# A change to a kernel

A Trainium2 kernel in raw Bass for eight cores. Each change is traced through the code before it is run; then its result is given, and at the end why.

## The inputs

From the reference program:

~~~python
kernel_name = 'mk_vit_tower_postln_d1_tok_img256_r4_b70ae5'
~~~

The reference program's inputs, by name, type and shape, before any split over the cores:

~~~text
x: float32 [128, 64, 64, 3]
L0_tok_fc0_w: float32 [3, 32]
L0_tok_fc0_b: float32 [32]
L0_tok_sw0: float32 [32, 32, 20, 20]
L0_tok_cw0: float32 [32, 32]
L0_tok_cb0: float32 [32]
L0_tok_sw1: float32 [32, 32, 20, 20]
L0_tok_cw1: float32 [32, 32]
L0_tok_cb1: float32 [32]
L0_tok_sw2: float32 [32, 32, 20, 20]
L0_tok_cw2: float32 [32, 32]
L0_tok_cb2: float32 [32]
L0_tok_sw3: float32 [32, 32, 20, 20]
L0_tok_cw3: float32 [32, 32]
L0_tok_cb3: float32 [32]
L0_tok_fc1_w: float32 [32, 64]
L0_tok_fc1_b: float32 [64]
L0_tok_fc2_w: float32 [64, 1]
L0_tok_fc2_b: float32 [1]
L0_attn_Wk: float32 [64, 64]
L0_attn_Wv: float32 [64, 64]
L0_attn_Wr: float32 [64, 64]
L0_attn_Wo: float32 [64, 64]
L0_attn_Wk_ffn: float32 [64, 256]
L0_attn_Wv_ffn: float32 [256, 64]
L0_attn_Wr_ffn: float32 [64, 64]
L0_attn_g1: float32 [64]
L0_attn_b1: float32 [64]
L0_attn_g2: float32 [64]
L0_attn_b2: float32 [64]
L0_attn_spatial_decay: float32 [64]
L0_attn_spatial_first: float32 [64]
L0_ffn_W1: float32 [64, 256]
L0_ffn_b1: float32 [256]
L0_ffn_Wg: float32 [256, 8]
L0_ffn_bg: float32 [8]
L0_ffn_Wd: float32 [8, 256, 64]
L0_ffn_bd: float32 [8, 64]
~~~

## The kernel

This version passes the check below. Parts that the changes do not touch are left out, as marked.

~~~python
from contextlib import ExitStack
import numpy as np
import concourse.bass as bass
from concourse import mybir
F32 = mybir.dt.float32
ALU = mybir.AluOpType
ACT = mybir.ActivationFunctionType
AX = mybir.AxisListType
B, HW, CH, MODES, LAYERS = 128, 64, 32, 20, 4
G = 16
CORES = B // G
PAIRS, QUADS = G // 2, G // 4
J = 4
OCTS = PAIRS // J
OCT = 2 * HW * HW
KR = 2 * MODES
HID, E = 256, 8
T64, CT = HW, HW
TOK, TILES = G * HW // 2, G * HW // 128
TAIL_W = (("ident", 128), ("wk", 128), ("wv", 128), ("wr", 128), ("wo", 128), ("wr_f", 128), ("wk_f", 2 * HID), ("w1", 2 * HID),
          ("wv_f", 2 * CT), ("wg", 2 * E), ("wd", 2 * E * CT), ("b1m", 2), ("bd", TOK), ("bg", TILES * E), ("rank", TILES * E),
          ("g1", 1), ("b1", 1), ("g2", 1), ("b2", 1), ("decay", 1), ("first", 1), ("eps", 1))
TAIL_WORDS = sum(words for name, words in TAIL_W)
NEG = -1e38
FC2_COLS = 15 + 32
FC = 128 + FC2_COLS
W_MODES = list(range(0, MODES, 2)) + list(range(1, MODES, 2))
def dft_tables():
    k, n = np.arange(MODES), np.arange(HW)
    ang = 2 * np.pi * np.outer(n, k) / HW
    cos, sin = np.cos(ang) / 8, np.sin(ang) / 8
    over_w = np.zeros((J, HW // 2, 2, 2, MODES // 2, 2, 2))
    over_h = np.zeros((2, HW, 4 * KR))
    h6 = over_h.reshape(2, HW, 2, 2, MODES, 2)
    back_h = np.zeros((128, 2, HW))
    rows = back_h[:2 * KR].reshape(2, 4, 2, 5, 2, HW)
    back_w = np.zeros((128, 2, HW))
    twice = np.where(k == 0, 1.0, 2.0)[:, None]
    for i in range(2):
        h6[i, :, 0, 0, :, i], h6[i, :, 0, 1, :, i] = cos, -sin
        h6[i, :, 1, 0, :, i], h6[i, :, 1, 1, :, i] = sin, cos
        rows[0, :, i, :, i], rows[1, :, i, :, i] = cos.T.reshape(4, 5, HW), -sin.T.reshape(4, 5, HW)
        back_w[KR * i:KR * i + KR, i] = np.concatenate([(twice * cos.T)[W_MODES], (-twice * sin.T)[W_MODES]])
    for i in range(J):
        for odd in range(2):
            over_w[i, :, odd, 0, :, i // 2, i % 2], over_w[i, :, odd, 1, :, i // 2, i % 2] = cos[:32, odd::2], -sin[:32, odd::2]
    return {"t_over_w": over_w.reshape(128, J * KR), "t_over_h": over_h.reshape(128, 4 * KR), "t_back_h": back_h.reshape(128, 128),
            "t_back_w": back_w.reshape(128, 128),
            "t_quads": np.repeat(np.eye(4), CH, axis=0)}
def build(nc, t, out):
    with ExitStack() as ctx:
        def sem(name):
            return ctx.enter_context(nc.semaphore(name))
        MODE_WORDS = CH // 2 * KR * G + 2 * 5 * MODES * CH
        fc0_w = ctx.enter_context(nc.sbuf_tensor("fc0_parts", [128, 256], F32))[:, :]
        WORDS = 53208 - 256 - MODE_WORDS
        arena = ctx.enter_context(nc.sbuf_tensor("arena", [128, WORDS], F32))
        with nc.sbuf_tensor("modes", [128, MODE_WORDS], F32) as modes:
            pass
        parts = ctx.enter_context(nc.sbuf_tensor("parts", [128, MODE_WORDS], F32))
        ps = ctx.enter_context(nc.psum_tensor("ps", [128, 8, 512], F32))
        top = [0]
        def take(n):
            top[0] += n
            assert top[0] <= WORDS, top
            return arena[:, top[0] - n:top[0]]
        over_w, over_h, back_h, back_w = take(J * KR), take(4 * KR), take(128), take(128)
        cwb = take(129)
        cw, cb = cwb[:, 0:128], cwb[:, 128:129]
        biases = take(3)
        fc0_b, fc1_b, fc2_b = (biases[:, i:i + 1] for i in range(3))
        x = take(OCTS * OCT)
        TW = 4096
        T = [take(TW), take(TW)]
        F2 = T[0]
        gel = [T[0][:, 1024 * i:1024 * i + 1024] for i in range(4)]
        Xt = take(3 * 1280 + 256)
        Z = arena[:, top[0] - 8192:top[0]]
        xin = [Z[:, 4096 * o:4096 * o + 4096] for o in range(OCTS)]
        VR = 2 * KR
        VROWS = 104 * CH
        Y = modes[:, 0:CH // 2 * KR * G]
        V = [Y[:, i * VROWS:(i + 1) * VROWS] for i in range(2)]
        SW = 5 * 8 * CH
        stage = take(SW)
        stage_last = Y[:, 2 * VROWS:2 * VROWS + SW]
        SF = 5 * MODES * CH
        S = modes[:, MODE_WORDS - 2 * SF:MODE_WORDS - SF]
        Sn = modes[:, MODE_WORDS - SF:MODE_WORDS]
        W = [take(8 * 128) for a in range(5)] + [Y[:, a * 1024:(a + 1) * 1024] for a in range(5)]
        W_ALL = arena[:, top[0] - 5 * 1024:top[0]]
        fc0_raw, fc_raw = modes[:, MODE_WORDS - 256:MODE_WORDS], S[:, 0:FC]
        ht = S[:, 512:1024]
        fc2_w = fc_raw[:, 128:FC]
        fc1_w = fc_raw[:, 0:128]
        x0_parts = [parts[:, i:i + 512] for i in (8192, 8704, 9216, 9728, 7168, 7680)]
        halves = [modes[:, MODE_WORDS - 2 * SF + 1024 * i:MODE_WORDS - 2 * SF + 1024 * i + 1024] for i in range(6)]
        SIDE = 2 * VROWS + SW
        ch, cl = ([parts[:, i + 512 * k:i + 512 * k + 512] for i in (SIDE, SIDE + 1024, 2 * VROWS)] for k in range(2))
        cw_hi, cw_lo = parts[:, SIDE + 2048:SIDE + 2176], parts[:, SIDE + 2176:SIDE + 2304]
        quads = take(4)
# ... lines 102 to 104 left out
        X_PIECES = [(0, 1024 * i, 1024 * i + 1024) for i in range(4)] + [(1, 0, 2048), (1, 2048, 3072), (1, 3072, 4096)]
        NCONST = 4
        consts, biases_loaded, quads_loaded, layer_w = (sem(n) for n in ("consts", "biases_loaded", "quads_loaded", "layer_w"))
        gated = sem("gated")
        xin_loaded = [sem(f"xin_loaded{i}") for i in range(len(X_PIECES))]
        fc0_loaded, fc0_cut, fc0_split, fc0_ps, x_dve = (sem(n) for n in ("fc0_loaded", "fc0_cut", "fc0_split", "fc0_ps", "x_dve"))
        xin_zeroed, idle_ready, xch_sb, xch_dve, xcl_sb, xcl_pool = (
            sem(n) for n in ("xin_zeroed", "idle_ready", "xch_sb", "xch_dve", "xcl_sb", "xcl_pool"))
        x_ready = sem("x_ready")
        halves_sb, halves_dve, t_sb, y_ps, y_sb = (sem(n) for n in ("halves_sb", "halves_dve", "t_sb", "y_ps", "y_sb"))
        f2_ps, f2_sb, xt_sb = sem("f2_ps"), sem("f2_sb"), sem("xt_sb")
        staged, w_spread, a_spread = [sem(f"staged{i}") for i in range(3)], sem("w_spread"), sem("a_spread")
        mix_ps, s_sb, sn_sb = sem("mix_ps"), sem("s_sb"), sem("sn_sb")
        v_loaded = [sem(f"v_loaded{i}") for i in range(4)]
        z_ps, z_dve, z_act, o_ps = sem("z_ps"), sem("z_dve"), sem("z_act"), sem("o_ps")
        cwh_sb, cw_sb, ch_dve, ch_sb, cl_sb, mixed = (sem(n) for n in ("cwh_sb", "cw_sb", "ch_dve", "ch_sb", "cl_sb", "mixed"))
        fc_loaded = sem("fc_loaded")
        fc1_ps, g_sb, fc2_ps, ht_sb = (sem(n) for n in ("fc1_ps", "g_sb", "fc2_ps", "ht_sb"))
        tp_ps = sem("tp_ps")
        tail_loaded, stored, dve_step, var_in, std_in = (sem(n) for n in ("tail_loaded", "stored", "dve_step", "var_in", "std_in"))
        ln_in, hT_sb, kvr_ps, y_in, wo_ps = sem("ln_in"), sem("hT_sb"), sem("kvr_ps"), sem("y_in"), sem("wo_ps")
        kf_ps, r2_ps, relu_sb, kk_sb, vf_ps = sem("kf_ps"), sem("r2_ps"), sem("relu_sb"), sem("kk_sb"), sem("vf_ps")
        w1_ps, hid_sb, hid_lo_sb, wd_split, lg_ps = (sem(n) for n in ("w1_ps", "hid_sb", "hid_lo_sb", "wd_split", "lg_ps"))
        prod_sb, ex_ps, gates_in, gT_ps, gT_sb = sem("prod_sb"), sem("ex_ps"), sem("gates_in"), sem("gT_ps"), sem("gT_sb")
        bd_ps, bd_sb, v_in, sig_sb, scan_in = sem("bd_ps"), sem("bd_sb"), sem("v_in"), sem("sig_sb"), sem("scan_in")
        top_in, past_in, p_in, exp_sb, logits_in = sem("top_in"), sem("past_in"), sem("p_in"), sem("exp_sb"), sem("logits_in")
        centred, summed, prod_act = sem("centred"), sem("summed"), sem("prod_act")
        pool_y, x1_in, hx_in, out_ready = sem("pool_y"), sem("x1_in"), sem("hx_in"), sem("out_ready")
        block = ctx.enter_context(nc.Block())
        def bank(i):
            return ps[:, i, :]
        Y_RING, F2_RING, S_RING, Z_RING = (2, 3, 6, 7), (4, 5, 1, 7), (0, 2, 3, 6), (2, 3, 1)
        OUT_RING = (4, 5, 6, 7, 0)
        AHEAD = len(OUT_RING)
        HID_RING, EX_RING, TP_BANKS = (0, 1, 2, 4), (3, 5, 6), ((0, 7), (6, 0), (6, 0))
        WARM_FIRST = 4
        WARM = (3, 1, 11, 3, 1, 4, 1, 1)
        FC1_PAIRS, FC2_BANK = (6, 4, 0), 2
        def fc_block(n):
            return G * (n % 2) + n // 2
        def fc_x(n):
            return x[own(n), 512 * fc_block(n // 2):512 * fc_block(n // 2) + 512]
        def own(n):
            return slice(64 * (n % 2), 64 * (n % 2) + 64)
        def r(ap):
            return ap.bitcast(mybir.dt.float32r)
        def bank8(i):
            return ps[:, i, :].rearrange("p (h w) -> p h w", h=8)
        def x_piece(c):
            o, c0 = divmod(512 * c, 4096)
            return [i for i, (a, b0, b1) in enumerate(X_PIECES) if a == o and b0 <= c0 < b1][0]
        def load_x(eng, pieces):
            for i in pieces:
                o, c0, c1 = X_PIECES[i]
                if o == 0 or c0 >= 512 * (X0_PARTS[8] - 8):
                    src = t["x"][o, :, c0:c1].rearrange("(o p) f -> o p f", o=1)
                    eng.dma_start(xin[o][:, c0:c1], src.to_broadcast([4, 32, c1 - c0])).then_inc(xin_loaded[i], 16)
                else:
                    eng.wait_ge(xin_zeroed, i - 3)
                    eng.dma_start(xin[1][0:32, c0:c1], t["x"][1, :, c0:c1]).then_inc(xin_loaded[i], 16)
        def xcols(c, i):
            o, k = divmod(c, 8)
            return x[:, o * OCT:(o + 1) * OCT].rearrange("p (h i w) -> p i h w", h=HW, i=2)[:, i, 8 * k:8 * k + 8, :]
        SP_V = 5
        NEAR_SPREADS = 2
        ACT_SPREADS = {7: 4, 12: 6}
        POOL_SPREADS = {n: i + 1 for i, n in enumerate(n for n in range(15) if n not in ACT_SPREADS)}
# ... lines 172 to 174 left out
        def x0_part(c):
            return x0_parts[c % 4 if c < 8 else 4 + X0_PARTS.index(c) - 8]
        def fc0_bank(p, i):
            return ((2 * p + 2) % 8 if p < FC0_FIRST else (0, 4)[p % 2]) + i
        def x0_done(p):
            return 3 * (p + 1) // 2 if p % 2 else 3 * p // 2 + 2
        def fc0_products(c):
            return 2 * FC0_ORDER.index(c) + 2
        def x_rows(l, u, hh):
            if l:
                return (l - 1) * 32 + 24 + 16 * (u // 2) + 8 * (hh + 1)
            b = 8 * (u // 2) + 4 * hh
            return x0_done(max(FC0_ORDER.index(c) for c in range(b, b + 4)))
        def half_sums(eng, ops, l, q, done):
            e, u, hh, odd = l * 16 + q, q // 4, q // 2 % 2, q % 2
            if e >= 6:
                eng.wait_ge(t_sb, e - 5)
            eng.wait_ge(x_ready, x_rows(l, u, hh))
            src = x[:, u // 2 * OCT:(u // 2 + 1) * OCT].rearrange(
                "p (h i v w) -> p i v h w", h=HW, i=2, v=2)[:, u % 2, :, 32 * hh:32 * hh + 32, :]
            ops.tensor_tensor(halves[e % 6].rearrange("p (h w) -> p h w", w=32), src[:, 0], src[:, 1],
                              ALU.subtract if odd else ALU.add).then_inc(done, 1)
        def spread(n, by_act=False):
            tt, a = divmod(n, 5)
            Q = 4 if tt < 2 else 2
            dst = W[n % 10].rearrange("p (m q f) -> p m q f", m=8, q=4)[:, :, 0:Q]
            src = (stage, stage, stage_last)[tt][:, a * 256:(a + 1) * 256].rearrange("p (m o f) -> p m o f", m=8, o=1)
            if by_act:
                for q in range(Q):
                    nc.scalar.activation(dst[:, :, q], src[:, :, 0], ACT.Identity,
                                         scale=quads[:, q:q + 1]).then_inc(a_spread, 1)
                return
            own = quads[:, 0:Q].rearrange("p (o q u) -> p o q u", o=1, u=1)
            nc.gpsimd.tensor_tensor(dst, src.to_broadcast([128, 8, Q, CH]), own.to_broadcast([128, 8, Q, CH]),
                                    ALU.mult).then_inc(w_spread, 1)
        def z_step(n):
            qd, k = divmod(n, 8)
            dst = Z[0:VR, :].rearrange("p (h r o) -> p o r h", h=HW, r=J)[:, :, qd % 2::2]
            return dst[:, 4 * k:4 * k + 4], bank(Z_RING[n % 3])[0:VR, :].rearrange("p (o r h) -> p o r h", o=4, r=2)
        def load_v(eng, l, first, gate):
            eng.wait_ge(s_sb, l * 15 + 15)
            gate(l, 0)
            for qd in range(QUADS):
                if qd >= 2:
                    eng.wait_ge(z_ps, l * 32 + 8 * (qd - 1))
                    gate(l, qd - 1)
                for n in range(SP_V) if first else range(SP_V, 8):
                    i, kr, rr = n // 4, n // 2 % 2, n % 2
                    if qd == 0 and kr and rr:
                        eng.wait_ge(sn_sb, l * 15 + 15)
                    p0 = 8 * (kr ^ rr) + 4 * (qd // 2) + 2 * i + qd % 2
                    src = (Sn if kr and rr else S)[p0:p0 + 113:16, :].rearrange("p (a f) -> p a f", a=5)
                    c0 = (2 * i + rr) * MODES * CH
                    eng.dma_start(V[qd % 2][KR * kr:KR * kr + KR, c0:c0 + MODES * CH],
                                  src).then_inc(v_loaded[2 * (1 - first) + qd % 2], 16)
        tail_w = W_ALL[:, 0:TAIL_WORDS]
        c0, cut = 0, {}
        for name, words in TAIL_W:
            cut[name] = tail_w[:, c0:c0 + words]
            c0 += words
        bufs = [x[:, TOK * i:TOK * i + TOK] for i in range(2 * G)]
        (dev, hT, decay_t, v_sb, r_sb, top_now, carry_e, new_e, past_e, now_e,
         past_p, now_v, den, x1, hx, r2_sb, vf_sb, moe, res) = bufs[:19]
        kk, hid = x[:, 19 * TOK:23 * TOK], x[:, 23 * TOK:27 * TOK]
        o_all, q_all, p_all = (x[:, 27 * TOK + (TOK + 8) * i:27 * TOK + (TOK + 8) * i + TOK + 1] for i in range(3))
        hid_hi, hid_lo, wd_hi, wd_lo = (parts[:, i:i + n] for i, n in ((0, 2048), (2048, 2048), (4096, 1024), (5120, 1024)))
        PROD, POOL_SUMS = (E + 1) * CT, TILES - 2
        ACT_PRODUCTS = (3, 6)
# ... lines 243 to 245 left out
        bn, mv, rstd = stats[0][:, 0:6 * TILES], stats[1][:, 0:2 * TILES], stats[2][:, 0:TILES]
        lg, gate, pmax, psum_e = stats[3], stats[4], stats[5][:, 0:TILES], stats[6][:, 0:TILES]
        spare, exps = stats[7], stats[8]
        gT = Z[:, PROD * TILES + 640:PROD * TILES + 768]
        def starts(ap):
            return ap.rearrange("p (q t) -> p q t", t=T64)[:, :, 0:1]
        def by_row(ap):
            return ap.rearrange("p (m h) -> p h m", h=4)
        def by_tile(ap):
            return ap.rearrange("p (h m) -> p h m", h=4)
        def part(ap, h):
            return ap[:, 128 * h:128 * h + 128]
        def products(n):
            acts = len([m for m in ACT_PRODUCTS if m <= n])
            return (prod_act, acts) if n in ACT_PRODUCTS else (prod_sb, n + 1 - acts)
        def gated_tile(n):
            return 2 * (n % 4) + n // 4
        def tail_tensor(pe):
            mm = nc.tensor.matmul
            def keep_warm(n):
                for _ in range(n):
                    mm(bank(3), cut["ident"], cut["wd"][:, 0:TOK], start=True, stop=True)
            def turn(i, src):
                for h in range(4):
                    pe.wait_ge(ln_in, 2 * i + h // 2 + 1)
                    ins = nc.tensor.transpose(part(bank(TP_BANKS[i][h // 2]), h % 2), part(src, h), cut["ident"])
                    if h % 2:
                        ins.then_inc(tp_ps, 1)
            def hidden(w, filled):
                for i in range(2):
                    for m in range(2):
                        c = HID * i + 128 * m
                        mm(bank(HID_RING[2 * i + m]), cut[w][:, c:c + 128], hT, start=True, stop=True).then_inc(filled, 1)
            pe.wait_ge(tail_loaded, 16)
            keep_warm(WARM[0])
# ... lines 281 to 283 left out
            for b, w in ((1, "wk"), (2, "wv"), (4, "wr")):
                mm(bank(b), cut[w], hT, start=True, stop=True).then_inc(kvr_ps, 1)
            keep_warm(WARM[2])
            pe.wait_ge(y_in, 1)
            for h in range(4):
                mm(part(bank(5), h), by_row(past_p)[:, h], cut["wo"], start=True, stop=True).then_inc(wo_ps, 1)
            keep_warm(WARM[3])
            turn(1, dev)
# ... lines 292 to 294 left out
            for h in range(4):
                mm(part(bank(7), h), part(hT, h), cut["wr_f"], start=True, stop=True).then_inc(r2_ps, 1)
            for i in range(2):
                pe.wait_ge(kk_sb, 2 * i + 2)
# ... lines 299 to 320 left out
            for n in range(TILES):
# ... lines 322 to 333 left out
                if n == 1:
                    pe.wait_ge(gates_in, 1)
                    nc.tensor.transpose(bank(0)[0:64, 0:128], gate, cut["ident"]).then_inc(gT_ps, 1)
                    mm(bank(1), cut["ident"], dev, start=True, stop=False)
                    pe.wait_ge(gT_sb, 1)
                    mm(bank(1), gT[0:64, :], cut["bd"][0:64, :], start=False, stop=True).then_inc(bd_ps, 1)
        def tail_scalar(act):
            tables = [0]
            def table(f):
                nc.scalar.activation(spare[:, tables[0]:tables[0] + 1], cut["eps"], f)
                tables[0] += 1
            def norm(i):
                act.wait_ge(var_in, i + 1)
                nc.scalar.activation(rstd, mv.rearrange("p (k s) -> p k s", s=2)[:, :, 1], ACT.Sqrt,
                                     bias=cut["eps"]).then_inc(std_in, 1)
            def turned(i, dst, gain=1.0, bias=0.0):
                for k in range(2):
                    act.wait_ge(tp_ps, 2 * i + k + 1)
                    src = bank(TP_BANKS[i][k])[:, 0:256].rearrange("p (h m) -> p h m", h=2)
                    nc.scalar.activation(dst[:, 2 * k:2 * k + 2], src, ACT.Identity, scale=gain, bias=bias).then_inc(hT_sb, 1)
            act.wait_ge(tail_loaded, 16)
            table(ACT.Sqrt)
# ... lines 356 to 400 left out
        def tail_gpsimd(pool):
            pool.wait_ge(tail_loaded, 16)
            pool.wait_ge(ht_sb, 1)
            for m in range(2):
                w = slice(TOK * m, TOK * m + TOK)
                nc.gpsimd.tensor_tensor(r(wd_hi[:, w]), cut["wd"][:, w], zero.to_broadcast([128, TOK]),
                                        ALU.add).then_inc(wd_split, 1)
                pool.wait_ge(wd_split, 2 * m + 1)
                nc.gpsimd.tensor_tensor(r(wd_lo[:, w]), cut["wd"][:, w], wd_hi[:, w], ALU.subtract).then_inc(wd_split, 1)
            pool.wait_ge(top_in, 1)
            nc.gpsimd.tensor_tensor(past_e, o_all[:, 0:TOK], top_now, ALU.subtract).then_inc(past_in, 1)
            pool.wait_ge(v_in, 1)
            pool.wait_ge(exp_sb, 3)
            nc.gpsimd.tensor_tensor(now_v, now_e, v_sb, ALU.mult).then_inc(pool_y, 1)
            pool.wait_ge(exp_sb, 4)
            pool.wait_ge(p_in, 1)
            nc.gpsimd.tensor_tensor(past_p, past_e, p_all[:, 0:TOK], ALU.mult).then_inc(pool_y, 1)
            pool.wait_ge(pool_y, 2)
            nc.gpsimd.tensor_tensor(past_p, past_p, now_v, ALU.add).then_inc(pool_y, 1)
            pool.wait_ge(pool_y, 3)
            pool.wait_ge(sig_sb, 1)
            nc.gpsimd.tensor_tensor(past_p, past_p, r_sb, ALU.mult).then_inc(pool_y, 1)
            pool.wait_ge(x1_in, 1)
            nc.gpsimd.tensor_tensor(hx, ht, x1, ALU.add).then_inc(hx_in, 1)
            for n in range(POOL_SUMS):
                k = gated_tile(n)
                pool.wait_ge(*products(n))
                lower, upper = (prod[k][:, c:c + E // 2 * CT] for c in (CT, CT + E // 2 * CT))
                nc.gpsimd.tensor_tensor(lower, lower, upper, ALU.add).then_inc(summed, 1)
        def tail_vector(dve):
            steps, norms = [0], [0]
            def step(ins):
                steps[0] += 1
                ins.then_inc(dve_step, 1)
                dve.wait_ge(dve_step, steps[0])
            tt, stt = nc.vector.tensor_tensor, nc.vector.scalar_tensor_tensor
            reduce = nc.vector.tensor_reduce
            def tile(ap, k):
                return ap[:, CT * k:CT * k + CT]
            def moments(src, k):
                return nc.vector.bn_stats(bn[:, 6 * k:6 * k + 6], tile(src, k))
            def aggregate(k):
                return nc.vector.bn_aggr(mv[:, 2 * k:2 * k + 2], bn[:, 6 * k:6 * k + 6])
            def tiles(ap):
                return ap.rearrange("p (k c) -> p k c", c=CT)
            def normalise(src, dst, done):
                norms[0] += 1
                dve.wait_ge(var_in, norms[0])
                means = mv.rearrange("p (k s) -> p k s", s=2)[:, :, 0:1]
                tt(tiles(dst), tiles(src), means.to_broadcast([128, TILES, CT]), ALU.subtract).then_inc(centred, 1)
                dve.wait_ge(std_in, norms[0])
                step(nc.vector.reciprocal(rstd, rstd))
                dve.wait_ge(centred, norms[0])
                for i in range(2):
                    half, k = dst[:, TOK // 2 * i:TOK // 2 * (i + 1)], slice(TILES // 2 * i, TILES // 2 * (i + 1))
                    scale = rstd[:, k].rearrange("p (k o) -> p k o", o=1).to_broadcast([128, TILES // 2, CT])
                    tt(tiles(half), tiles(half), scale, ALU.mult).then_inc(done, 1)
            def layer_norm(src, dst, done):
                for k in range(TILES):
                    ins = moments(src, k)
                step(ins)
                for k in range(TILES):
                    ins = aggregate(k)
                ins.then_inc(var_in, 1)
                normalise(src, dst, done)
# ... lines 466 to 470 left out
            nc.vector.tensor_scalar(cut["first"], cut["first"], 1.0 / T64, None, ALU.mult)
# ... lines 472 to 482 left out
            step(nc.vector.memset(starts(o_prev), NEG))
            stt(top_now, k_ps, cut["first"], o_prev, ALU.add, ALU.max).then_inc(top_in, 1)
            dve.wait_ge(top_in, 1)
            stt(now_e, k_ps, cut["first"], top_now, ALU.add, ALU.subtract).then_inc(scan_in, 1)
            dve.wait_ge(exp_sb, 2)
            step(nc.vector.tensor_tensor_scan(q_all[:, 1:TOK + 1], carry_e, new_e, 0.0, ALU.mult, ALU.add))
# ... lines 489 to 518 left out
            def te(ap):
                return ap.rearrange("p (k e) -> p k e", e=E)
            def over_e(ap):
                return ap.rearrange("p (k o) -> p k o", o=1).to_broadcast([128, TILES, E])
# ... lines 523 to 532 left out
            step(nc.vector.reciprocal(psum_e, psum_e))
            tt(te(gate), te(gate), over_e(psum_e), ALU.mult).then_inc(gates_in, 1)
            dve.wait_ge(gates_in, 1)
            def product(n):
                k = gated_tile(n)
                dve.wait_ge(ex_ps, n + 1)
                tt(prod[k][:, CT:PROD].rearrange("p (e c) -> p e c", e=E), bank(EX_RING[n % 3]).rearrange("p (e c) -> p e c", e=E),
                   gate[:, E * k:E * k + E].rearrange("p (e o) -> p e o", o=1).to_broadcast([128, E, CT]),
                   ALU.mult).then_inc(prod_sb, 1)
            def expert_sum(n):
                k = gated_tile(n)
                dve.wait_ge(bd_sb, 1)
                if n < POOL_SUMS:
                    dve.wait_ge(summed, n + 1)
                else:
                    dve.wait_ge(*products(n))
                m = 1 + (E // 2 if n < POOL_SUMS else E)
                step(reduce(tile(moe, k), prod[k][:, 0:CT * m].rearrange("p (e c) -> p c e", e=m), AX.X, ALU.add))
                step(moments(moe, k))
                return aggregate(k)
# ... lines 553 to 556 left out
            for n in range(2, TILES):
                if n not in ACT_PRODUCTS:
                    product(n)
                expert_sum(n - 2)
            expert_sum(TILES - 2)
            expert_sum(TILES - 1).then_inc(var_in, 1)
            normalise(moe, res, out_ready)
        @block.gpsimd
        def _(pool):
            def gate(l, i):
                pool.wait_ge(gated, l * 3 + i + 1)
                nc.gpsimd.tensor_tensor(gate_out, zero, zero, ALU.add).then_inc(gated, 1)
            pool.dma_start(biases, t["fc_b"]).then_inc(biases_loaded, 16)
            pool.dma_start(quads, t["t_quads"]).then_inc(quads_loaded, 16)
            nc.gpsimd.memset(zero, 0.0).then_inc(gated, 1)
            pool.wait_ge(gated, 1)
            for c in (c for c in X0_PARTS if c not in DVE_HIGH):
                pool.wait_ge(xin_loaded[x_piece(c)], 16)
                if 4 <= c < 8:
                    pool.wait_ge(fc0_ps, fc0_products(c - 4))
                nc.gpsimd.tensor_tensor(r(x0_part(c)), xin[c // 8][:, 512 * (c % 8):512 * (c % 8) + 512],
                                        zero.to_broadcast([128, 512]), ALU.add).then_inc(xch_sb, 1)
            pool.wait_ge(xch_sb, len(X0_PARTS) - len(DVE_HIGH))
            for c in X0_PARTS[8:]:
                hi = x0_part(c)[64:128, :]
                nc.gpsimd.tensor_tensor(r(hi), xin[1][64:128, 512 * (c - 8):512 * (c - 8) + 512], hi,
                                        ALU.subtract).then_inc(xcl_pool, 1)
            pool.wait_ge(xcl_pool, len(X0_PARTS) - 8)
            def fold(l, quarters):
                for q in quarters:
                    half_sums(pool, nc.gpsimd, l, q, halves_sb)
            fold(0, range(0, 16, 2))
            pool.wait_ge(quads_loaded, 16)
            pool.wait_ge(staged[0], 16)
            for n in range(5):
                spread(n)
            for l in range(LAYERS):
                pool.wait_ge(staged[1], l * 16 + 16)
                for n in (5, 6, 8, 9):
                    pool.wait_ge(f2_ps, l * 12 + (9 if n < 7 else 10))
                    spread(n)
                pool.wait_ge(staged[2], l * 16 + 16)
                for n in (10, 11, 13, 14):
                    pool.wait_ge(mix_ps, l * 15 + n - 9)
                    spread(n)
                load_v(pool, l, False, gate)
                if l + 1 < LAYERS:
                    for i, count in enumerate((SP_V, 8 - SP_V)):
                        for k in range(2):
                            pool.wait_ge(v_loaded[2 * i + k], 32 * (l + 1) * count)
                    fold(l + 1, range(6))
                    pool.wait_ge(staged[0], l * 16 + 32)
                    for n in range(NEAR_SPREADS):
                        spread(n)
                    fold(l + 1, range(6, 16))
                    for n in range(NEAR_SPREADS, 5):
                        spread(n)
            pool.wait_ge(gated, 3 * LAYERS + 1)
            tail_gpsimd(pool)
        @block.sync
        def _(sp):
            load_x(sp, range(1))
            sp.dma_start(fc0_raw, t["fc0_w"]).then_inc(fc0_loaded, 16)
            load_x(sp, range(1, 7))
            for dst, name in ((over_w, "t_over_w"), (over_h, "t_over_h"),
                              (back_h, "t_back_h"), (back_w, "t_back_w")):
                sp.dma_start(dst, t[name]).then_inc(consts, 16)
            sp.dma_start(stage, t["sw"][0, 0:128]).then_inc(staged[0], 16)
            sp.wait_ge(w_spread, 5)
            sp.dma_start(stage, t["sw"][0, 128:256]).then_inc(staged[1], 16)
            for l in range(LAYERS):
                sp.wait_ge(x_ready, l * 32 + 24)
                sp.dma_start(cwb, t["cwb"][l]).then_inc(layer_w, 16)
                sp.wait_ge(f2_ps, l * 12 + 12)
                sp.dma_start(stage_last[0:64, :], t["sw"][l, 256:320]).then_inc(staged[2], 16)
                load_v(sp, l, True, lambda l, i: None)
                sp.wait_ge(w_spread, l * 13 + 13)
                if l + 1 < LAYERS:
                    sp.wait_ge(a_spread, l * 6 + 4)
                    sp.dma_start(stage, t["sw"][l + 1, 0:128]).then_inc(staged[0], 16)
                    sp.wait_ge(w_spread, l * 13 + 18)
                    sp.dma_start(stage, t["sw"][l + 1, 128:256]).then_inc(staged[1], 16)
            sp.wait_ge(mix_ps, LAYERS * 15)
            sp.dma_start(tail_w, t["tail_w"]).then_inc(tail_loaded, 16)
            for i, count in enumerate((SP_V, 8 - SP_V)):
                for k in range(2):
                    sp.wait_ge(v_loaded[2 * i + k], 32 * LAYERS * count)
            sp.dma_start(fc_raw, t["fc_w"]).then_inc(fc_loaded, 16)
            for i in range(2):
                c = slice(TOK // 2 * i, TOK // 2 * (i + 1))
                sp.wait_ge(out_ready, i + 1)
                sp.dma_start(out[:, c], res[:, c]).then_inc(stored, 16)
            sp.wait_ge(stored, 32)
        @block.tensor
        def _(pe):
            mm = nc.tensor.matmul
            pe.wait_ge(idle_ready, 1)
            for n in range(WARM_FIRST):
                mm(bank(1), idle[:, 0:128], idle, start=True, stop=True)
            pe.wait_ge(fc0_split, 2)
            def fc0(p):
# ... lines 658 to 666 left out
                for i in range(2):
                    w = slice(128 * i, 128 * i + 128)
                    lhsT, rhs = ((r(fc0_w[:, w]), r(x0_part(c))) if c in X0_PARTS else
                                 (fc0_raw[:, w], xin[1][:, 512 * (c - 8):512 * (c - 8) + 512]))
                    mm(bank(fc0_bank(p, i)), lhsT, rhs, start=True, stop=True).then_inc(fc0_ps, 1)
            for p in range(FC0_FIRST):
                fc0(p)
            for l in range(LAYERS):
# ... lines 675 to 693 left out
                for n in range(12):
                    tt, k = divmod(n, 4)
                    M = 128 if tt < 2 else 64
# ... lines 697 to 700 left out
                    for c in range(4):
                        for ri in range(2):
                            for p in range(0, M, 64):
                                c0 = ((4 * k + c) * 2 + ri) * MODES * G + tt * 128 + p
                                m = mm(bank(F2_RING[n % 4])[p:p + 64, 2 * KR * c:2 * KR * c + 2 * KR], Y[:, c0:c0 + 64],
                                       over_h[:, 2 * KR * ri:2 * KR * ri + 2 * KR], start=ri == 0, stop=ri == 1)
                    m.then_inc(f2_ps, 1)
                for n in range(15):
                    tt, a = divmod(n, 5)
                    P = 128 if tt < 2 else 64
# ... lines 711 to 715 left out
                    if n >= 4:
                        pe.wait_ge(s_sb, l * 15 + n - 3)
                    for b in range(4):
                        for k2 in range(2):
                            c0 = tt * 1280 + (5 * b + a) * 64
                            lhsT = Xt[0:P, c0 + 32 * k2:c0 + 32 * k2 + 32]
                            o = bank(S_RING[n % 4])[32 * b:32 * b + 32, 0:2 * P].rearrange("p (q k o) -> p q k o", k=2, o=CH)
                            c1 = (2 * b + k2) * 128
                            m = mm(o[:, :, k2], lhsT, W[n % 10][0:P, c1:c1 + P], start=True, stop=True)
                    m.then_inc(mix_ps, 1)
                def back_over_h(qd, steps=range(8)):
                    for i, count in enumerate((SP_V, 8 - SP_V)):
                        pe.wait_ge(v_loaded[2 * i + qd % 2], l * 32 * count + 16 * count * (qd // 2 + 1))
                    for k in steps:
                        n = 8 * qd + k
                        if n >= 3:
                            pe.wait_ge(z_dve if n % 2 else z_act, l * 16 + (n - 1) // 2)
                        for c in range(4):
                            m = mm(bank(Z_RING[n % 3])[0:VR, 128 * c:128 * c + 128],
                                   V[qd % 2][0:VR, 4 * k + c:VR * CH:CH], back_h[0:VR, :], start=True, stop=True)
                        m.then_inc(z_ps, 1)
                def channels(n):
                    o = bank(OUT_RING[n % 5])
                    pe.wait_ge(ch_dve if n < 2 else ch_sb, l * 2 + n + 1 if n < 2 else l * 30 + n - 1)
                    mm(o, r(cw_hi), r(ch[n % 3]), start=True, stop=False)
                    mm(o, r(cw_lo), r(ch[n % 3]), start=False, stop=False)
                    pe.wait_ge(cl_sb, l * 32 + n + 1)
                    mm(o, r(cw_hi), r(cl[n % 3]), start=False, stop=False).then_inc(mixed, 1)
                def finish(o):
                    pe.wait_ge(z_dve, l * 16 + 8 * (o + 1))
                    pe.wait_ge(z_act, l * 16 + 8 * (o + 1))
                    for k in range(16):
# ... lines 748 to 751 left out
                        for h in range(4):
                            z0 = (4 * k + h) * 128
                            m = mm(bank(OUT_RING[n % 5])[:, 128 * h:128 * h + 128], Z[0:VR, z0:z0 + 128],
                                   back_w[0:VR, :], start=False, stop=h == 3)
                        m.then_inc(o_ps, 1)
                pe.wait_ge(cw_sb, l + 1)
                for n in range(AHEAD):
                    if n == 2:
                        pe.wait_ge(s_sb, l * 15 + 15)
                    channels(n)
                back_over_h(0)
# ... lines 763 to 771 left out
            def fc2(n):
                v, half = divmod(n, 2)
                q, b = 2 * half + v % 2, v // 2
                pe.wait_ge(g_sb, v + 1)
                ins = mm(bank(FC2_BANK)[32 * q:32 * q + 32, :], fc2_w[:, 15 - b:47 - b], gel[v % 4][:, 512 * half:512 * half + 512],
                         start=b == 0, stop=b == G - 1)
                if half:
                    ins.then_inc(fc2_ps, 1)
# ... lines 780 to 795 left out
        def _(act):
            act.wait_ge(biases_loaded, 16)
            def x0(p):
                for i in range(2):
                    if i and p in DVE_X0.values():
                        continue
                    if p - 1 in DVE_X0.values():
                        act.wait_ge(x_dve, list(DVE_X0.values()).index(p - 1) + 1)
                    act.wait_ge(fc0_ps, 2 * p + i + 1)
                    ins = nc.scalar.activation(xcols(FC0_ORDER[p], i), bank8(fc0_bank(p, i)), ACT.Identity, bias=fc0_b)
                    if i == 0 or p % 2:
                        ins.then_inc(x_ready, 1)
            for p in range(FC0_FIRST):
                x0(p)
            for l in range(LAYERS):
# ... lines 811 to 813 left out
                for n in range(32):
                    u, k = divmod(n, 8)
                    act.wait_ge(y_ps, l * 32 + n + 1)
                    dst = Y[:, k * 1280:(k + 1) * 1280].rearrange("p (k i w) -> p k i w", i=2, w=8)
                    src = bank(Y_RING[n % 4])[:, 0:320].rearrange("p (k i w) -> p k i w", i=2, w=2)
                    nc.scalar.activation(dst[:, :, :, 2 * u:2 * u + 2], src, ACT.Identity).then_inc(y_sb, 1)
                    if l == 0 and n < 8 * OCTS - FC0_FIRST:
                        x0(FC0_FIRST + n)
                def high_x(n):
                    if n >= 3:
                        act.wait_ge(mixed, l * 32 + n - 2)
                    nc.scalar.activation(r(ch[n % 3]), x[:, 512 * n:512 * n + 512], ACT.Identity).then_inc(ch_sb, 1)
                act.wait_ge(quads_loaded, 16)
                act.wait_ge(staged[1], l * 16 + 16)
                act.wait_ge(f2_ps, l * 12 + 10)
                spread(7, by_act=True)
                for n in range(15):
                    tt, a = divmod(n, 5)
                    if n == 4:
                        act.wait_ge(staged[2], l * 16 + 16)
                        act.wait_ge(mix_ps, l * 15 + 3)
                        spread(12, by_act=True)
                    w = 256 if tt < 2 else 128
                    c0 = a * 640 + 256 * tt
                    act.wait_ge(s_sb, l * 15 + n + 1)
                    nc.scalar.mul(Sn[:, c0:c0 + w], S[:, c0:c0 + w], -1.0).then_inc(sn_sb, 1)
                act.wait_ge(layer_w, l * 16 + 16)
                for n in range(2, AHEAD):
                    high_x(n)
                for n in range(32):
                    if n % 16 == 0:
                        for m in range(n + 1, n + 16, 2):
                            act.wait_ge(z_ps, l * 32 + m + 1)
                            dst, src = z_step(m)
                            nc.scalar.activation(dst, src, ACT.Identity).then_inc(z_act, 1)
                        for m in range(19 if n else AHEAD, n + AHEAD + 3):
                            high_x(m)
# ... lines 851 to 863 left out
        def _(dve):
            nc.vector.memset(idle, 0.0).then_inc(idle_ready, 1)
            for o, c0, c1 in X_PIECES[4:6]:
                nc.vector.memset(xin[o][:, c0:c1], 0.0).then_inc(xin_zeroed, 1)
            dve.wait_ge(fc0_loaded, 16)
            nc.vector.tensor_copy(r(fc0_w), fc0_raw).then_inc(fc0_cut, 1)
# ... lines 870 to 873 left out
            def turn(l, u, quarter):
                e = l * 16 + 4 * u + quarter
                hh, odd = divmod(quarter, 2)
                if l == 0 and odd:
                    dve.wait_ge(halves_dve, e // 2 + 1)
                else:
                    dve.wait_ge(halves_sb, e - 7 if l else e // 2 + 1)
                src = halves[e % 6].rearrange("p (h w) -> p h w", w=32)
                dst = T[u % 2][:, 2048 * odd:2048 * odd + 2048].rearrange(
                    "p (c h e) -> p h c e", h=HW, e=2)[:, 32 * hh:32 * hh + 32]
                nc.vector.transpose(dst, src).then_inc(t_sb, 1)
            def fold_and_turn(u, hh):
                half_sums(dve, nc.vector, 0, 4 * u + 2 * hh + 1, halves_dve)
                turn(0, u, 2 * hh)
                turn(0, u, 2 * hh + 1)
            def x0(p):
                dve.wait_ge(biases_loaded, 16)
                dve.wait_ge(fc0_ps, 2 * p + 2)
                nc.vector.tensor_scalar(xcols(FC0_ORDER[p], 1), bank8(fc0_bank(p, 1)), fc0_b, None, ALU.add).then_inc(x_dve, 1)
            for c in range(8):
                if c in DVE_HIGH:
# ... lines 895 to 908 left out
            for l in range(LAYERS):
# ... lines 910 to 920 left out
                for n in range(12):
                    tt, k = divmod(n, 4)
                    M = 128 if tt < 2 else 64
# ... lines 924 to 928 left out
                    src = bank(F2_RING[n % 4])[0:M, 0:8 * KR].rearrange("p (g k c) -> p k g c", g=4, c=2)
                    nc.vector.tensor_copy(dst[:, :, 4 * k:4 * k + 4], src).then_inc(f2_sb, 1)
                    if k == 3:
                        dve.wait_ge(f2_sb, l * 12 + n + 1)
                        dst = Xt[0:M, tt * 1280:(tt + 1) * 1280].rearrange("p (x k r i) -> p r x k i",
                                                                           x=MODES, k=4, r=2)
                        for ri in range(2):
                            m = nc.vector.transpose(dst[:, ri], F2[0:M, c0 + 640 * ri:c0 + 640 * ri + 640])
                        m.then_inc(xt_sb, 1)
                dve.wait_ge(xt_sb, l * 3 + 3)
                dve.wait_ge(layer_w, l * 16 + 16)
                nc.vector.tensor_copy(r(cw_hi), cw).then_inc(cwh_sb, 1)
                def low_x(n):
                    src = x[:, 512 * n:512 * n + 512]
                    if n < 2:
                        nc.vector.tensor_copy(r(ch[n]), src).then_inc(ch_dve, 1)
                        dve.wait_ge(ch_dve, l * 2 + n + 1)
                    else:
                        dve.wait_ge(ch_sb, l * 30 + n - 1)
                    nc.vector.tensor_tensor(r(cl[n % 3]), src, ch[n % 3], ALU.subtract).then_inc(cl_sb, 1)
                for n in range(15):
                    tt, a = divmod(n, 5)
                    w = 256 if tt < 2 else 128
                    dve.wait_ge(mix_ps, l * 15 + n + 1)
                    c0 = a * 640 + 256 * tt
                    nc.vector.tensor_copy(S[:, c0:c0 + w], bank(S_RING[n % 4])[:, 0:w]).then_inc(s_sb, 1)
                    if n == 0:
                        dve.wait_ge(cwh_sb, l + 1)
                        nc.vector.tensor_tensor(r(cw_lo), cw, cw_hi, ALU.subtract).then_inc(cw_sb, 1)
                    if n in (3, 6):
                        low_x(n // 3 - 1)
                dve.wait_ge(w_spread, l * 13 + 13)
                dve.wait_ge(a_spread, l * 6 + 6)
                for n in range(2, AHEAD):
                    low_x(n)
                for n in range(32):
                    if n % 2 == 0:
                        if n == 16:
                            dve.wait_ge(o_ps, l * 32 + 16)
                        dve.wait_ge(z_ps, l * 32 + n + 1)
                        dst, src = z_step(n)
                        nc.vector.tensor_copy(dst, src).then_inc(z_dve, 1)
                    if n == 15:
                        for m in range(AHEAD, 16):
                            low_x(m)
                    if n in (18, 22, 26):
                        low_x(n // 4 + 12)
                for n in range(19, 2 * G):
                    low_x(n)
                    if n in (22, 24, 26, 28) and l + 1 < LAYERS:
                        turn(l + 1, 0, n // 2 - 11)
            dve.wait_ge(fc2_ps, 2 * G)
            nc.vector.tensor_scalar(ht, bank(FC2_BANK), fc2_b, None, ALU.add).then_inc(ht_sb, 1)
            dve.wait_ge(ht_sb, 1)
            tail_vector(dve)
def twice(a):
    n = a.shape[1]
    d = np.zeros((128, 2 * n), a.dtype)
    d[:64, :n], d[64:, n:] = a, a
    return d
def tail_weights(a):
    A, F = "L0_attn_", "L0_ffn_"
    halves = lambda w: w.reshape(2, 128, -1).transpose(1, 0, 2).reshape(128, -1)
    column = lambda v: np.tile(v, 2).reshape(128, 1)
    bd = np.zeros((128, TOK), a[F + "bd"].dtype)
    for k in range(TILES):
        bd[E * k:E * k + E, CT * k:CT * k + CT] = a[F + "bd"]
    w = {"ident": np.eye(128, dtype=np.float32), "wk": twice(a[A + "Wk"]), "wv": twice(a[A + "Wv"]), "wr": twice(a[A + "Wr"]),
         "wo": twice(a[A + "Wo"]), "wr_f": twice(a[A + "Wr_ffn"]), "wk_f": twice(a[A + "Wk_ffn"]),
         "w1": twice(a[F + "W1"]), "wv_f": halves(a[A + "Wv_ffn"]), "wg": halves(a[F + "Wg"]),
         "wd": halves(a[F + "Wd"].transpose(1, 0, 2)), "b1m": a[F + "b1"].reshape(2, 128).T, "bd": bd,
         "bg": np.tile(a[F + "bg"], (128, TILES)),
         "rank": np.tile(np.arange(E, 0, -1).astype(np.float32), (128, TILES)),
# ... lines 1002 to 1004 left out
    return np.concatenate([w[name] for name, words in TAIL_W], axis=1)
def laid_out(inputs):
# ... lines 1007 to 1011 left out
    F = a["x"].dtype
# ... lines 1013 to 1028 left out
    d["fc_b"] = np.stack([np.tile(a["L0_tok_fc0_b"], 4), np.tile(a["L0_tok_fc1_b"], 2),
# ... lines 1030 to 1035 left out
def kernel(**inputs):
    import concourse.bacc as bacc
    from concourse.bass_utils import run_bass_kernel_spmd
    nc = bacc.Bacc("TRN2", target_bir_lowering=False, num_devices=1)
    in_maps = laid_out(inputs)
    t = {k: nc.dram_tensor(k, v.shape, F32, kind="ExternalInput").ap() for k, v in in_maps[0].items()}
    out = nc.dram_tensor("out", (128, TOK), F32, kind="ExternalOutput").ap()
    build(nc, t, out)
    r = run_bass_kernel_spmd(nc, in_maps, core_ids=list(range(CORES)))
    h = np.stack([r.results[c]["out"] for c in range(CORES)])
    return h.reshape(CORES, 2, OCTS, 2, 16, 4, 2, CT).transpose(0, 2, 1, 3, 6, 4, 5, 7).reshape(B, HW, CT)
~~~

## The check

Each version is built for the chip and then run in the instruction-level simulator with its race detector on. The run must end, and the outputs must be finite and agree with the reference within bounds. A version can fail by a data race, a semaphore race, a deadlock, NaN or inf, wrong values, a read of memory that it has not written, or a refusal by the build. The simulator fills memory that was never written with NaN and refuses most reads of bytes that still belong to an earlier tile. The race detector takes semaphore waits and drains, with what follows from them, as order. Queue order serves between TensorE's matmuls and transposes, except in the row-tile case below; on another engine it does not order a compute instruction's write after an earlier compute instruction's read, whatever the distance. It also counts as data races, when nothing orders them, two engines on one PSUM bank and 32-partition quadrant, reads included; two matmuls from different row tiles of one tiling mode into one bank and quadrant; and two Pool instructions in which different Q7 cores both read or both write the same 16 partitions, the cores being counted from each operand's start partition. A wait on an engine's compute instruction covers its earlier compute instructions. Most reads of SBUF or PSUM bytes last written under another tensor's name are refused, padding included.

## Change 1, to the kernel above

~~~diff
--- before.py
+++ after.py
@@ -40,7 +40,7 @@
         h6[i, :, 0, 0, :, i], h6[i, :, 0, 1, :, i] = cos, -sin
         h6[i, :, 1, 0, :, i], h6[i, :, 1, 1, :, i] = sin, cos
         rows[0, :, i, :, i], rows[1, :, i, :, i] = cos.T.reshape(4, 5, HW), -sin.T.reshape(4, 5, HW)
-        back_w[KR * i:KR * i + KR, i] = np.concatenate([(twice * cos.T)[W_MODES], (-twice * sin.T)[W_MODES]])
+        back_w[64 * i:64 * i + MODES, i], back_w[64 * i + 32:64 * i + 32 + MODES, i] = (twice * cos.T)[W_MODES], (-twice * sin.T)[W_MODES]
     for i in range(J):
         for odd in range(2):
             over_w[i, :, odd, 0, :, i // 2, i % 2], over_w[i, :, odd, 1, :, i // 2, i % 2] = cos[:32, odd::2], -sin[:32, odd::2]
@@ -77,10 +77,10 @@
         Xt = take(3 * 1280 + 256)
         Z = arena[:, top[0] - 8192:top[0]]
         xin = [Z[:, 4096 * o:4096 * o + 4096] for o in range(OCTS)]
-        VR = 2 * KR
+        VR = 128
         VROWS = 104 * CH
         Y = modes[:, 0:CH // 2 * KR * G]
-        V = [Y[:, i * VROWS:(i + 1) * VROWS] for i in range(2)]
+        V = [Y[:, 0:VROWS], Y[:, VROWS:2 * VROWS], T[1], T[0]]
         SW = 5 * 8 * CH
         stage = take(SW)
         stage_last = Y[:, 2 * VROWS:2 * VROWS + SW]
@@ -115,7 +115,7 @@
         f2_ps, f2_sb, xt_sb = sem("f2_ps"), sem("f2_sb"), sem("xt_sb")
         staged, w_spread, a_spread = [sem(f"staged{i}") for i in range(3)], sem("w_spread"), sem("a_spread")
         mix_ps, s_sb, sn_sb = sem("mix_ps"), sem("s_sb"), sem("sn_sb")
-        v_loaded = [sem(f"v_loaded{i}") for i in range(4)]
+        v_loaded = [sem(f"v_loaded{i}") for i in range(8)]
         z_ps, z_dve, z_act, o_ps = sem("z_ps"), sem("z_dve"), sem("z_act"), sem("o_ps")
         cwh_sb, cw_sb, ch_dve, ch_sb, cl_sb, mixed = (sem(n) for n in ("cwh_sb", "cw_sb", "ch_dve", "ch_sb", "cl_sb", "mixed"))
         fc_loaded = sem("fc_loaded")
@@ -207,17 +207,16 @@
             own = quads[:, 0:Q].rearrange("p (o q u) -> p o q u", o=1, u=1)
             nc.gpsimd.tensor_tensor(dst, src.to_broadcast([128, 8, Q, CH]), own.to_broadcast([128, 8, Q, CH]),
                                     ALU.mult).then_inc(w_spread, 1)
+        def s_part(s, tt, a):
+            return s[:, a * 640:a * 640 + 640].rearrange("p (o y) -> p o y", o=CH)[:, :, 8 * tt:min(8 * tt + 8, MODES)]
         def z_step(n):
             qd, k = divmod(n, 8)
-            dst = Z[0:VR, :].rearrange("p (h r o) -> p o r h", h=HW, r=J)[:, :, qd % 2::2]
-            return dst[:, 4 * k:4 * k + 4], bank(Z_RING[n % 3])[0:VR, :].rearrange("p (o r h) -> p o r h", o=4, r=2)
+            dst = Z[0:VR, :].rearrange("p (h r o) -> p h r o", h=HW, r=J)[:, :, qd % 2::2]
+            return dst[:, :, :, 4 * k:4 * k + 4], bank(Z_RING[n % 3])[0:VR, :].rearrange("p (o r h) -> p h r o", o=4, r=2)
         def load_v(eng, l, first, gate):
             eng.wait_ge(s_sb, l * 15 + 15)
-            gate(l, 0)
+            gate(l)
             for qd in range(QUADS):
-                if qd >= 2:
-                    eng.wait_ge(z_ps, l * 32 + 8 * (qd - 1))
-                    gate(l, qd - 1)
                 for n in range(SP_V) if first else range(SP_V, 8):
                     i, kr, rr = n // 4, n // 2 % 2, n % 2
                     if qd == 0 and kr and rr:
@@ -225,8 +224,8 @@
                     p0 = 8 * (kr ^ rr) + 4 * (qd // 2) + 2 * i + qd % 2
                     src = (Sn if kr and rr else S)[p0:p0 + 113:16, :].rearrange("p (a f) -> p a f", a=5)
                     c0 = (2 * i + rr) * MODES * CH
-                    eng.dma_start(V[qd % 2][KR * kr:KR * kr + KR, c0:c0 + MODES * CH],
-                                  src).then_inc(v_loaded[2 * (1 - first) + qd % 2], 16)
+                    eng.dma_start(V[qd][KR * kr:KR * kr + KR, c0:c0 + MODES * CH],
+                                  src).then_inc(v_loaded[4 * (1 - first) + qd], 16)
         tail_w = W_ALL[:, 0:TAIL_WORDS]
         c0, cut = 0, {}
         for name, words in TAIL_W:
@@ -563,8 +562,8 @@
             normalise(moe, res, out_ready)
         @block.gpsimd
         def _(pool):
-            def gate(l, i):
-                pool.wait_ge(gated, l * 3 + i + 1)
+            def gate(l):
+                pool.wait_ge(gated, l + 1)
                 nc.gpsimd.tensor_tensor(gate_out, zero, zero, ALU.add).then_inc(gated, 1)
             pool.dma_start(biases, t["fc_b"]).then_inc(biases_loaded, 16)
             pool.dma_start(quads, t["t_quads"]).then_inc(quads_loaded, 16)
@@ -602,8 +601,8 @@
                 load_v(pool, l, False, gate)
                 if l + 1 < LAYERS:
                     for i, count in enumerate((SP_V, 8 - SP_V)):
-                        for k in range(2):
-                            pool.wait_ge(v_loaded[2 * i + k], 32 * (l + 1) * count)
+                        for qd in range(QUADS):
+                            pool.wait_ge(v_loaded[4 * i + qd], 16 * (l + 1) * count)
                     fold(l + 1, range(6))
                     pool.wait_ge(staged[0], l * 16 + 32)
                     for n in range(NEAR_SPREADS):
@@ -611,7 +610,7 @@
                     fold(l + 1, range(6, 16))
                     for n in range(NEAR_SPREADS, 5):
                         spread(n)
-            pool.wait_ge(gated, 3 * LAYERS + 1)
+            pool.wait_ge(gated, LAYERS + 1)
             tail_gpsimd(pool)
         @block.sync
         def _(sp):
@@ -629,7 +628,7 @@
                 sp.dma_start(cwb, t["cwb"][l]).then_inc(layer_w, 16)
                 sp.wait_ge(f2_ps, l * 12 + 12)
                 sp.dma_start(stage_last[0:64, :], t["sw"][l, 256:320]).then_inc(staged[2], 16)
-                load_v(sp, l, True, lambda l, i: None)
+                load_v(sp, l, True, lambda l: None)
                 sp.wait_ge(w_spread, l * 13 + 13)
                 if l + 1 < LAYERS:
                     sp.wait_ge(a_spread, l * 6 + 4)
@@ -639,8 +638,8 @@
             sp.wait_ge(mix_ps, LAYERS * 15)
             sp.dma_start(tail_w, t["tail_w"]).then_inc(tail_loaded, 16)
             for i, count in enumerate((SP_V, 8 - SP_V)):
-                for k in range(2):
-                    sp.wait_ge(v_loaded[2 * i + k], 32 * LAYERS * count)
+                for qd in range(QUADS):
+                    sp.wait_ge(v_loaded[4 * i + qd], 16 * LAYERS * count)
             sp.dma_start(fc_raw, t["fc_w"]).then_inc(fc_loaded, 16)
             for i in range(2):
                 c = slice(TOK // 2 * i, TOK // 2 * (i + 1))
@@ -725,14 +724,16 @@
                     m.then_inc(mix_ps, 1)
                 def back_over_h(qd, steps=range(8)):
                     for i, count in enumerate((SP_V, 8 - SP_V)):
-                        pe.wait_ge(v_loaded[2 * i + qd % 2], l * 32 * count + 16 * count * (qd // 2 + 1))
+                        pe.wait_ge(v_loaded[4 * i + qd], 16 * count * (l + 1))
                     for k in steps:
                         n = 8 * qd + k
                         if n >= 3:
                             pe.wait_ge(z_dve if n % 2 else z_act, l * 16 + (n - 1) // 2)
                         for c in range(4):
-                            m = mm(bank(Z_RING[n % 3])[0:VR, 128 * c:128 * c + 128],
-                                   V[qd % 2][0:VR, 4 * k + c:VR * CH:CH], back_h[0:VR, :], start=True, stop=True)
+                            for part in range(4):
+                                c0 = part * 640 + (4 * k + c) * MODES
+                                m = mm(bank(Z_RING[n % 3])[32 * part:32 * part + 32, 128 * c:128 * c + 128],
+                                       V[qd][:, c0:c0 + 32], back_h, start=True, stop=True)
                         m.then_inc(z_ps, 1)
                 def channels(n):
                     o = bank(OUT_RING[n % 5])
@@ -833,10 +834,8 @@
                         act.wait_ge(staged[2], l * 16 + 16)
                         act.wait_ge(mix_ps, l * 15 + 3)
                         spread(12, by_act=True)
-                    w = 256 if tt < 2 else 128
-                    c0 = a * 640 + 256 * tt
                     act.wait_ge(s_sb, l * 15 + n + 1)
-                    nc.scalar.mul(Sn[:, c0:c0 + w], S[:, c0:c0 + w], -1.0).then_inc(sn_sb, 1)
+                    nc.scalar.mul(s_part(Sn, tt, a), s_part(S, tt, a), -1.0).then_inc(sn_sb, 1)
                 act.wait_ge(layer_w, l * 16 + 16)
                 for n in range(2, AHEAD):
                     high_x(n)
@@ -950,8 +949,8 @@
                     tt, a = divmod(n, 5)
                     w = 256 if tt < 2 else 128
                     dve.wait_ge(mix_ps, l * 15 + n + 1)
-                    c0 = a * 640 + 256 * tt
-                    nc.vector.tensor_copy(S[:, c0:c0 + w], bank(S_RING[n % 4])[:, 0:w]).then_inc(s_sb, 1)
+                    src = bank(S_RING[n % 4])[:, 0:w].rearrange("p (y o) -> p o y", o=CH)
+                    nc.vector.tensor_copy(s_part(S, tt, a), src).then_inc(s_sb, 1)
                     if n == 0:
                         dve.wait_ge(cwh_sb, l + 1)
                         nc.vector.tensor_tensor(r(cw_lo), cw, cw_hi, ALU.subtract).then_inc(cw_sb, 1)
@@ -975,6 +974,8 @@
                         low_x(n // 4 + 12)
                 for n in range(19, 2 * G):
                     low_x(n)
+                    if n == 22:
+                        dve.wait_ge(z_ps, l * 32 + 32)
                     if n in (22, 24, 26, 28) and l + 1 < LAYERS:
                         turn(l + 1, 0, n // 2 - 11)
             dve.wait_ge(fc2_ps, 2 * G)
~~~

### Trace

1. The diff, hunk by hunk.
 - `back_w` rows: `64*i` (cos) and `64*i+32` (sin), 20 rows each.
 - `VR` becomes 128. `V` becomes four buffers: two in `Y`, then `T[1]` and `T[0]`.
 - `v_loaded` grows from 4 to 8 semaphores.
 - `s_part` is new: a view of `S`/`Sn` as (o, y). `z_step` gets its dims reordered.
 - `load_v` loses its `z_ps` waits and later gates, and writes `V[qd]` with `v_loaded[4*(1-first)+qd]`.
 - `gate` takes one argument, with `gated` counts `l+1` and a final `LAYERS+1`. Pool and SP wait for 16 per DMA per quad.
 - `back_over_h` issues four matmuls of M=32 per `c`, on quadrants `32*part`, with K=128.
 - ACT and DVE write `Sn`/`S` through `s_part`.
 - DVE gains a `z_ps` wait of `l*32+32` at `n == 22`.

2. Is the `back_w` layout right? The old output row was `40*i + 20*rr + y`. The new one is `32*part + j` with part = 2i+rr, so `64*i + 32*rr + y`. The table places cos at 64i..64i+19 and sin at 64i+32..64i+51, each a (20, 64) block into a (20, 64) slice. The remaining rows stay zero from `np.zeros`. Rows 20..31 of each quadrant receive products of the next channel's columns, and `back_w` multiplies them by zero, provided that they are finite.

3. Does `s_part` store the same numbers? PSUM columns are (q k o), so y = 8tt + 2q + k and o is innermost; `"p (y o) -> p o y"` gives [128, 32, 8] for tt<2 and [128, 32, 4] for tt=2. The destination `[:, :, 8*tt:min(8*tt+8, 20)]` is 0:8, 8:16, 16:20. The shapes agree. It is an fp32 read of PSUM with three dims and a write to SBUF, legal on DVE. `Sn` uses the same view, SBUF to SBUF on ACT. The DMA source is still five runs of 640 words per row, so `V` columns become part*640 + o*20 + y, which is what `c0 = part * 640 + (4 * k + c) * MODES` picks.

4. Bounds and finiteness of the wide reads. The last `c0` is 1920 + 31*20 = 2540, and it reads to 2572, inside 3328 and 4096. DMAs fill rows 0..79 and columns 0..2559. Rows 80..127 meet zeros: `back_h` is filled only in `back_h[:2 * KR]`. For `V[0]`, `V[1]` those bytes (Y columns 0..2571 and 3328..5899) were written on 128 partitions by ACT's `Y` copies, partly again by `spread` into W[5..9], all under the name `modes`. `T` was written on 128 partitions by `turn`. This holds as far as NaN goes, so long as nothing else reuses the bytes.

5. PSUM legality. Each matmul has K=128 at row tile 0 and output on one 32-partition quadrant of banks 2, 3 or 1, `start=True, stop=True`. Nothing accumulates there, and column tiles may share a bank on disjoint partitions. `OUT_RING` holds 4, 5, 6, 7, 0, so its open groups are in other banks and their written bits are untouched.

6. `z_step` shapes: dst is [128, 64, 2, 4], and src `"p (o r h) -> p h r o"` is also [128, 64, 2, 4]. Equal, element for element as before.

7. Semaphores. SP issues n=0..4 per quad and Pool n=5..7. For l=0, quad 2, `v_loaded[2]` reaches 80 and `v_loaded[6]` reaches 48. PE waits `16*count*(l+1)` = 80 and 48. At l=3 it is 320 and 192, the totals of four layers. `gated`: the memset makes 1, gate l waits l+1 and increments, so the final value is 5 = `LAYERS + 1`. The next layer's increments need `s_sb` of that layer, which lies behind the DVE, PE and Pool work of this one. These counts close.

8. Where do `T[1]` and `T[0]` lie? `T = [take(4096), take(4096)]`, then `Xt = take(3 * 1280 + 256)`, which is 4096 words. With base b at `T[0]`: T[0] = b..b+4095, T[1] = b+4096..b+8191, Xt = b+8192..b+12287, and top is b+12288. Next comes `Z = arena[:, top[0] - 8192:top[0]]`, so Z = b+4096..b+12287. Z is therefore `T[1]` followed by `Xt`. `V[2]` is `T[1]`, the first 4096 columns of `Z`. `V[3]` = `T[0]` lies outside.

9. Is `V[2]` in use while `Z` is written? Take layer 0. After `s_sb` ≥ 15, SP issues five DMAs for each of quads 0, 1, 2, 3 with no wait between, apart from `sn_sb` at quad 0. Those of quad 2 write `T[1]` rows 0..79, columns 0..1279, and rows 0..39, columns 1280..1919. Pool does the same with n=5..7. Meanwhile PE `back_over_h(0)` waits only for `v_loaded[0]` ≥ 80 and `v_loaded[4]` ≥ 48. It gives `z_ps` = 1, on which DVE runs `z_step(0)`: Z columns h*128 + r*32 + 0..3 for r = 0, 2 and h = 0..63, rows 0..127. For h = 0..19 these columns are 0..2500, within the `V[2]` bytes.

10. Does any line order the two? DVE's chain before `z_step(0)` is `z_ps` ← PE ← `v_loaded[0]`, `v_loaded[4]`. The quad 2 DMAs signal `v_loaded[2]` and `v_loaded[6]`, which PE awaits only in `back_over_h(2)`. The skill's page on DMA says that completion is not FIFO per issuing engine and that only the full semaphore count means landed, so quad 0's counts say nothing of quad 2. The DMA side has lost `eng.wait_ge(z_ps, ...)`, and even that would not cover the DVE write. ACT's `z_step(1)` has the same conflict. Nothing closes it.

11. Values, briefly. Even with early DMAs, `z_step` 0..15 overwrites `V[2]` before PE reads it for quad 2, and `z_step(16)` onward writes `T[1]` while PE still reads `V[2]` for later k; `z_ps` ≥ n+1 covers step n alone. Wrong numbers would follow too, with a further race between PE reads and DVE/ACT writes.

12. `V[3]` in `T[0]`: `F2` reads end at `xt_sb` 3, before `s_sb` 15. The new wait `z_ps` ≥ l*32+32 at n=22 holds `turn(l+1, 0, ...)` until PE has read it. This part is sound. Lines 763-771 and the middle of `finish` are left out, but PE's order there cannot order the quad 2 DMAs against `z_step(0)`, whose wait is met by quad 0.

13. Weighing: layouts, tables, counts and PSUM use hold. The decisive fault is `V[2]` = `T[1]` lying inside `Z`, with DMA writes and DVE/ACT writes to the same bytes unordered on every schedule. The build has no reason to refuse it and all waits can be met. The forecast is a data race in layer 0, with wrong values as the runner-up.

Verdict before the run: it fails with a data race (chance of passing: 2 in 100).

### Result

The version failed with a data race.

~~~text
RaceCondition: Single-core race (core 0)
WRITE(arena) without proper synchronization with prior op WRITE(arena) that updates v_loaded6 to 16, but this WRITE only waited on v_loaded6 >= 0. The prior op is SDMA packets on SWDGE queue 0 (qPoolDynamic) engines 0,1,2,3,4,5,6,7 (#8 on engine 0).
Prior Instruction I-135 :  PL DMACopy out=[dt.float32@arena_set+23108:[[36312, 40], [1, 1], [1, 640]]] in=[dt.float32@modes_set+243200:[[266240, 8], [640, 5], [1, 640]]] queue=qPoolDynamic mode=Copy oob_is_err=True cce_op=AluOpType.bypass single_packet=False ant_dge_precooked=False  update:S[v_loaded6]+=16
Current Instruction I-8548 : DVE TensorCopy wait:S[z_ps]>=1 out=[dt.float32@arena_set+21188:[[36312, 128], [64, 128], [1, 4]]] in=[dt.float32@ps_set+1024:[[4096, 128], [1, 64], [64, 2], [128, 4]]]  update:S[z_dve]++1
~~~

## Trying a fix

Steps 8 to 10 found it: I-135 is Pool's quad 2 DMA into V[2], arena column 21188, signalling v_loaded6; I-8548 is z_step(0) into Z, same column, waiting only z_ps 1. V[2] needs other storage; W[2..4] is idle after s_sb 15, provided tail_w waits.

~~~diff
--- before.py
+++ after.py
@@ -81,5 +81,4 @@
         VROWS = 104 * CH
         Y = modes[:, 0:CH // 2 * KR * G]
-        V = [Y[:, 0:VROWS], Y[:, VROWS:2 * VROWS], T[1], T[0]]
         SW = 5 * 8 * CH
         stage = take(SW)
@@ -90,4 +89,5 @@
         W = [take(8 * 128) for a in range(5)] + [Y[:, a * 1024:(a + 1) * 1024] for a in range(5)]
         W_ALL = arena[:, top[0] - 5 * 1024:top[0]]
+        V = [Y[:, 0:VROWS], Y[:, VROWS:2 * VROWS], W_ALL[:, 2 * 1024:5 * 1024], T[0]]
         fc0_raw, fc_raw = modes[:, MODE_WORDS - 256:MODE_WORDS], S[:, 0:FC]
         ht = S[:, 512:1024]
@@ -637,4 +637,5 @@
                     sp.dma_start(stage, t["sw"][l + 1, 128:256]).then_inc(staged[1], 16)
             sp.wait_ge(mix_ps, LAYERS * 15)
+            sp.wait_ge(z_ps, LAYERS * 32 - 8)
             sp.dma_start(tail_w, t["tail_w"]).then_inc(tail_loaded, 16)
             for i, count in enumerate((SP_V, 8 - SP_V)):
~~~

V[2] now has 3072 finite columns, 2572 read, outside Z, with no new space. Next-layer spread(2) follows a fold that waits for t_sb 16(l+1)+1, and that turn follows z_ps 32(l+1). tail_w waits for quad 2's last step. Those orders need no later Pool or SP work, so a deadlock is unlikely. The risk is an unseen use of W, or a fault in the changed layout that the race hid. Chance of passing: 84 in 100.

The patched version passed the check.

The pass confirms that nothing races with `V[2]` in `W[2..4]`; it was not run on a chip. The patch cures the fault and keeps four buffers. It gives up `V[2]` in `T[1]`, and `tail_w` may no longer load during quads 0 to 2. The `tail_w` wait was not tested alone. "arena column 21188" is the start of `V[2]` and of the DVE write; I-135 itself starts at 23108.

## Why change 1 failed

The deciding rule, from the Trainium skill's DMA page, is that only a DMA's full semaphore count shows that its data has landed. The counts that PE awaited before `z_step(0)` belonged to other DMAs. Before the change both `V` buffers lay in `Y`, outside `Z`, and `load_v` waited for `z_ps` before reusing one. A chip would be harmed too (not run): two unordered writers share bytes, and later `z_step`s overwrite loaded `V[2]` data.

The trace in hindsight. The forecast was right, by the right cause. Steps 8 to 10 decided it, and b = 17092 puts `T[1]` at the message's 21188.
Step 9: "columns 0..2500" should end at 2499 (19*128 + 64 + 3).
Step 10: "even that would not cover the DVE write" is false for `z_step(0)`. The lost wait was `z_ps` >= 8 for quad 2, and PE step 7 had waited `z_dve` >= 3, so steps 0, 2 and 4 were done.
Step 11: "covers step n alone" is false; that wait covers every PE step up to n.
Step 11's second fault, `Z` writes against PE reads of `V[2]`, is likely but no run showed it; the patched version lacks it. Step 12 named left-out lines but did not rest on them.

To carry over. When a ring of DMA destinations is widened into existing scratch, compare each new buffer's start and end with every other name over that storage, such as an alias carved by `top[0] - n`. Then check that every other write to those bytes is ordered, directly or through other engines: either it is done before the DMA is issued, or it comes after the DMA's full count and after the last read of what the DMA brought.
